# A change to a kernel

A Trainium2 kernel in raw Bass. Each change is traced through the code before it is run; then its result is given, and at the end why.

## The inputs

From the reference program:

~~~python
kernel_name = 'mk_decoder_postln_d1_seqx_r8_c48b53'
~~~

The reference program's inputs, by name, type and shape:

~~~text
x: float32 [64, 64, 256]
ctx_2048: float32 [64, 64, 256]
itok_BxS_0_1023: int32 [64, 64]
L0_attn_Wq: float32 [256, 2048]
L0_attn_Wk: float32 [256, 2048]
L0_attn_Wv: float32 [256, 2048]
L0_attn_Wproj: float32 [2048, 256]
L0_attn_q_rms_w: float32 [128]
L0_attn_k_rms_w: float32 [128]
L0_attn_subln_w: float32 [128]
L0_xattn_W_kvc: float32 [256, 64]
L0_xattn_W_dq: float32 [256, 96]
L0_xattn_W_uq: float32 [96, 2048]
L0_xattn_W_qr: float32 [96, 1024]
L0_xattn_W_uk: float32 [64, 2048]
L0_xattn_W_kr: float32 [64, 64]
L0_xattn_W_uv: float32 [64, 2048]
L0_xattn_W_o: float32 [2048, 256]
L0_ffn_w_gate: float32 [1024, 256]
L0_ffn_w_up: float32 [1024, 256]
L0_ffn_w_down: float32 [256, 1024]
~~~

## The kernel

This version passes the check below. Parts that the changes do not touch are left out, as marked.

~~~python
import concourse.bass as bass
from concourse import mybir
from concourse.alu_op_type import AluOpType as ALU
from contextlib import ExitStack
F32 = mybir.dt.float32
BF16 = mybir.dt.bfloat16
I32 = mybir.dt.int32
ACT = mybir.ActivationFunctionType
AX = mybir.AxisListType.X
P = 128
B, T, C = 64, 64, 256
TOK = B * T
H, D = 16, 128
CC = C // P
TILE = 512
NT = TOK // TILE
PB = TILE // P
NB = TOK // P
BT = TILE // T
KVC, QC, R = 64, 96, 64
HP = H // 2
DFF = 1024
FC = DFF // P
EPS = 1e-5
NEG = -1e30
EXP_LN = "natural_log_exp_and_others"
LOOKBACK = 8
MAGIC = 12582912.0
PASSES = ((0, 0), (0, 1), (1, 0))
def wait(eng, sem, count):
    if not isinstance(count, int) or count > 0:
        eng.wait_ge(sem, count)
def high(tile, rows, lo, hi):
    return tile[rows, lo:hi].bitcast(BF16)[:, 1::2]
def slots(eng, slot, heads, inner=NT, lags=4):
    last = heads * inner
    for j in range(inner):
        slot(0, j, j, lambda lag: lag <= j)
    with eng.Fori(1, heads) as h:
        for j in range(inner):
            slot(h, j, h * inner + j, lambda lag: True)
    for j in range(lags - 1):
        slot(heads, j, last + j, lambda lag: lag > j)
def at(tile, i):
    return tile[:, i] if isinstance(i, int) else tile[:, bass.ds(i, 1)].squeeze(1)
def build(nc, a, out):
    ctx = ExitStack()
    with ctx:
        def sem(name):
            return ctx.enter_context(nc.semaphore(name))
        def sb(name, shape, dt, where=ctx):
            return where.enter_context(nc.sbuf_tensor(name, shape, dt))
        X = sb("X", [P, NB, C], F32)
        ident = sb("ident", [P, P], F32)
        eps_col = sb("eps_col", [P, 1], F32)
        with ExitStack() as part:
            self_attention(nc, a, X, ident, eps_col, sem, lambda n, s, d: sb(n, s, d, part), part)
        with ExitStack() as part:
            layer_norm(nc, X, eps_col, sem, lambda n, s, d: sb(n, s, d, part), "ln1")
        with ExitStack() as part:
            cross_attention(nc, a, X, ident, sem, lambda n, s, d: sb(n, s, d, part), part)
        with ExitStack() as part:
            layer_norm(nc, X, eps_col, sem, lambda n, s, d: sb(n, s, d, part), "ln2")
        with ExitStack() as part:
            feed_forward(nc, a, X, ident, sem, lambda n, s, d: sb(n, s, d, part), part)
        with ExitStack() as part:
            layer_norm(nc, X, eps_col, sem, lambda n, s, d: sb(n, s, d, part), "ln3", out)
def self_attention(nc, a, X, ident, eps_col, sem, sb, part):
    W = sb("W", [P, 2, 3, CC, H * D], BF16)
    xT = sb("xT", [P, 2, CC, TOK], BF16)
    Wp = sb("Wp", [P, 2, H, C], BF16)
# ... lines 72 to 77 stand in the diff
        s_st = [sem("s_stage0"), sem("s_stage1")]
        s_hi, s_lo, s_scaled, s_w = sem("s_stage_hi"), sem("s_stage_lo"), sem("s_wproj_scaled"), sem("s_qkw")
        half = TOK // 2
        ROW = CC * H * D
        loads = []
        for i in range(2):
            loads.append((a["xT"].rearrange("(c p) t -> p c t", p=P)[:, :, i * half:(i + 1) * half],
                          [xT[:, k, :, i * half:(i + 1) * half] for k in range(2)], CC))
        for i, n in enumerate(("L0_attn_Wq", "L0_attn_Wk", "L0_attn_Wv")):
            loads.append((a[n].rearrange("(c p) n -> p c n", p=P), [W[:, k, i] for k in range(2)], CC))
        loads.append((a["L0_attn_Wproj"].rearrange("(h p) n -> p h n", p=P), [Wp[:, k] for k in range(2)], H))
        def staged(i):
            return stage[:, i % 2].rearrange("p (c n) -> p c n", c=loads[i][2])
        with nc.Block() as block:
            @block.sync
            def _(sp):
                for i, (src, _, _) in enumerate(loads):
                    if i >= 2:
                        sp.wait_ge(s_lo, i - 1)
                    sp.dma_start(staged(i), src).then_inc(s_st[i % 2], 16)
                    if i == 0:
                        for k, n in enumerate(("q_rms_w", "k_rms_w", "subln_w")):
                            sp.dma_start(qkw[:, k:k + 1], a["L0_attn_" + n].rearrange("(p o) -> p o", o=1)).then_inc(s_const, 16)
                        sp.dma_start(ident[:, :], a["ident"]).then_inc(s_const, 16)
                        sp.dma_start(bias[:, :, :], a["bias"].rearrange("p (h n) -> p h n", h=H)).then_inc(s_const, 16)
                sp.dma_start(X[:, :, :], a["x"].rearrange("(n p) c -> p n c", p=P)).then_inc(s_x, 16)
                sp.wait_ge(s_x, 16)
            @block.scalar
            def _(act):
                for i, (_, dst, _) in enumerate(loads):
                    act.wait_ge(s_st[i % 2], 16 * (i // 2 + 1))
                    if i == len(loads) - 1:
                        act.wait_ge(s_scaled, 1)
                    nc.scalar.activation(dst[0], staged(i), ACT.Copy).then_inc(s_hi, 1)
            @block.vector
# ... lines 113 to 118 stand in the diff
                for i, (_, dst, _) in enumerate(loads):
                    dve.wait_ge(s_st[i % 2], 16 * (i // 2 + 1))
                    if i == len(loads) - 1:
                        nc.vector.tensor_scalar(stage[:, i % 2], stage[:, i % 2], qkw[:, 2:3], None,
                                                ALU.mult).then_inc(s_scaled, 1)
                    dve.wait_ge(s_hi, i + 1)
# ... lines 125 to 153 stand in the diff
            def project(dst, w, h, tok):
                last = None
                for c in range(CC):
                    for i, (u, z) in enumerate(PASSES):
# ... lines 158 to 202 stand in the diff
                    for b in range(PB):
                        last = nc.tensor.matmul(pyP[:, b * P:(b + 1) * P], v[:, vb, b, :], probsT[:, b * P:(b + 1) * P],
                                                start=True, stop=True)
                    last.then_inc(s_y, 1)
                if has(0):
                    wait(pe, s_bias, n)
                    for b in range(PB):
                        for c in range(CC):
                            for i, (u, z) in enumerate(PASSES):
                                last = nc.tensor.matmul(svP[:, b * D:(b + 1) * D],
                                                        xT[:, u, c, j * TILE + b * P:j * TILE + (b + 1) * P],
# ... lines 214 to 316 stand in the diff
    mean, var = sb(tag + "_mean", [P, NB], F32), sb(tag + "_var", [P, NB], F32)
    gap, rstd, shift = sb(tag + "_gap", [P, NB], F32), sb(tag + "_rstd", [P, NB], F32), sb(tag + "_shift", [P, NB], F32)
    s_stats, s_small, s_ln, s_rstd, s_shift = (sem(f"{tag}_{n}") for n in ("stats", "small", "ln", "rstd", "shift"))
    s_dve, s_act, s_out = sem(tag + "_dve"), sem(tag + "_act"), sem(tag + "_out")
    own = PB // 2
    with nc.Block() as block:
        @block.vector
        def _(dve):
            with dve.Fori(0, NT) as j:
                for b in range(PB):
                    nc.vector.bn_stats(at(stats, j * PB + b), at(X, j * PB + b)).then_inc(s_stats, 1)
            dve.wait_ge(s_stats, NB)
            nc.vector.tensor_tensor(mean[:, :], stats[:, :, 1], stats[:, :, 4], ALU.add).then_inc(s_small, 1)
            nc.vector.tensor_tensor(gap[:, :], stats[:, :, 1], stats[:, :, 4], ALU.subtract).then_inc(s_small, 1)
            nc.vector.tensor_tensor(var[:, :], stats[:, :, 2], stats[:, :, 5], ALU.add).then_inc(s_small, 1)
            dve.wait_ge(s_small, 3)
            nc.vector.tensor_scalar(mean[:, :], mean[:, :], 0.5, None, ALU.mult).then_inc(s_small, 1)
            nc.vector.scalar_tensor_tensor(gap[:, :], gap[:, :], 0.25, gap[:, :], ALU.mult, ALU.mult).then_inc(s_small, 1)
            dve.wait_ge(s_small, 5)
            nc.vector.scalar_tensor_tensor(var[:, :], var[:, :], 1.0 / C, gap[:, :], ALU.mult, ALU.add).then_inc(s_small, 1)
            dve.wait_ge(s_rstd, 1)
            nc.vector.scalar_tensor_tensor(shift[:, :], mean[:, :], -1.0, rstd[:, :], ALU.mult, ALU.mult).then_inc(s_shift, 1)
            with dve.Fori(0, NT) as j:
                for b in range(own):
                    x = at(X, j * PB + b)
                    last = nc.vector.tensor_scalar(x, x, mean[:, bass.ds(j * PB + b, 1)], rstd[:, bass.ds(j * PB + b, 1)],
                                                   ALU.subtract, ALU.mult)
                last.then_inc(s_dve, 1)
        @block.scalar
        def _(act):
            nc.scalar.preload_act_table_set(EXP_LN)
            act.wait_ge(s_small, 6)
            nc.scalar.activation(rstd[:, :], var[:, :], ACT.Ln, bias=eps_col[:, :]).then_inc(s_ln, 1)
            act.wait_ge(s_ln, 1)
            nc.scalar.activation(rstd[:, :], rstd[:, :], ACT.Exp, scale=-0.5).then_inc(s_rstd, 1)
            act.wait_ge(s_shift, 1)
            with act.Fori(0, NT) as j:
                for b in range(own, PB):
                    x = at(X, j * PB + b)
                    last = nc.scalar.activation(x, x, ACT.Identity, bias=shift[:, bass.ds(j * PB + b, 1)],
                                                scale=rstd[:, bass.ds(j * PB + b, 1)])
                last.then_inc(s_act, 1)
        if out is not None:
            @block.sync
            def _(sp):
                dst = out.rearrange("(n p) c -> p n c", p=P)
                with sp.Fori(0, NT) as j:
                    sp.wait_ge(s_dve, j + 1)
                    sp.wait_ge(s_act, j + 1)
                    sp.dma_start(dst[:, bass.ds(j * PB, PB), :], X[:, bass.ds(j * PB, PB), :]).then_inc(s_out, 16)
                sp.wait_ge(s_out, 16 * NT)
def cross_attention(nc, a, X, ident, sem, sb, part):
    qc = sb("qc", [P, 2, TOK], BF16)
# ... lines 370 to 372 left out
    WB = sb("WB", [P, 2, HP, C], BF16)
    mask = sb("mask", [P, B, T], F32)
    tabs = sb("tabs", [P, 4, T], F32)
    s_setup = sem("x_setup")
    with ExitStack() as own:
        def tmp(name, shape, dt=F32):
            return own.enter_context(nc.sbuf_tensor(name, shape, dt))
        def ps(name, n=TILE):
            return own.enter_context(nc.psum_tensor(name, [P, n], F32))
# ... lines 382 to 387 left out
        wo = tmp("wo", [P, H, C])
# ... lines 389 to 391 left out
        s_ld, s_ctx = sem("x_loads"), sem("x_ctx")
        n_loads = 16
        with ExitStack() as fold:
            AP_ = fold.enter_context(nc.psum_tensor("foldA", [P, H * KVC], F32))
            BP_ = fold.enter_context(nc.psum_tensor("foldB", [P, HP * C], F32))
            s_A, s_B, s_whi, s_wlo, s_z, s_m = (sem("x_" + n) for n in ("A", "B", "whi", "wlo", "zero", "mask"))
# ... lines 398 to 407 left out
            with nc.Block() as block:
                @block.sync
                def _(sp):
# ... lines 411 to 421 left out
                    for dst, src in loads:
                        sp.dma_start(dst, src).then_inc(s_ld, 16)
# ... lines 424 to 430 left out
                def _(pe):
# ... lines 432 to 435 left out
                    for h in range(H):
                        o = KVC * (h % 2)
                        last = nc.tensor.matmul(BP_[o:o + KVC, (h // 2) * C:(h // 2 + 1) * C], uvT[:, h, :], wo[:, h, :], start=True, stop=True)
                    last.then_inc(s_B, 1)
                @block.scalar
                def _(act):
                    act.wait_ge(s_ld, 13 * 16)
                    act.wait_ge(s_z, 1)
                    for i, (src, dst) in enumerate(splits):
                        if src is foldA:
                            act.wait_ge(s_A, 1)
                        if src is foldB:
                            act.wait_ge(s_B, 1)
                        nc.scalar.activation(dst(0), src, ACT.Copy).then_inc(s_whi, 1)
                @block.vector
                def _(dve):
# ... lines 452 to 454 left out
                    nc.vector.tensor_tensor(mask[:, :, :], segf[:, :].unsqueeze(2).to_broadcast([P, B, T]),
                                            keys[:, :].unsqueeze(1).to_broadcast([P, B, T]), ALU.subtract).then_inc(s_m, 1)
                    dve.wait_ge(s_m, 2)
                    nc.vector.tensor_tensor(mask[:, :, :], mask[:, :, :], mask[:, :, :], ALU.mult).then_inc(s_m, 1)
                    dve.wait_ge(s_m, 3)
                    nc.vector.tensor_scalar(mask[:, :, :], mask[:, :, :], (LOOKBACK / 2) ** 2, NEG, ALU.is_gt, ALU.mult).then_inc(s_m, 1)
                    for i, (src, dst) in enumerate(splits):
                        dve.wait_ge(s_whi, i + 1)
                        nc.vector.tensor_tensor(dst(1), src, dst(0), ALU.subtract).then_inc(s_wlo, 1)
        kvP, krP, ksP, tkP, qcP = ps("kvP"), ps("krP"), ps("ksP"), ps("tkP"), ps("qcP")
        xtP = ps("xtP", CC * TILE)
        n_ = ("chi", "clo", "kv", "kf", "kr", "krr", "kss", "kf2", "khi", "klo", "tk", "tke", "xt", "xhi", "xlo", "qc", "qhi", "qlo", "krs")
        t_ = {n: sem("xp_" + n) for n in n_}
        with nc.Block() as block:
            @block.sync
            def _(sp):
                src = a["ctxT"].rearrange("(c p) t -> p c t", p=P)
                for j in range(NT):
                    if j:
                        sp.wait_ge(t_["clo"], j)
                    sp.dma_start(ctxf[:, :, :], src[:, :, j * TILE:(j + 1) * TILE]).then_inc(s_ctx, 16)
            @block.tensor
            def _(pe):
                for j in range(NT):
                    for c in range(CC):
                        for b in range(PB):
                            if c == 0 and b == 0 and j:
                                pe.wait_ge(t_["xlo"], j)
                            last = nc.tensor.transpose(xtP[:, c * TILE + b * P:c * TILE + (b + 1) * P],
                                                       X[:, j * PB + b, c * P:(c + 1) * P], ident[:, :])
# ... lines 485 to 488 left out
                    for c in range(CC):
                        for i, (u, z) in enumerate(PASSES):
# ... lines 491 to 495 left out
                    for b in range(PB):
                        for c in range(CC):
                            for i, (u, z) in enumerate(PASSES):
# ... lines 499 to 504 left out
                    for c in range(CC):
                        for i, (u, z) in enumerate(PASSES):
# ... lines 507 to 515 left out
            def _(act):
                for j in range(NT):
                    tok = slice(j * TILE, (j + 1) * TILE)
# ... lines 519 to 521 left out
                    nc.scalar.activation(ctxT[:, 0], ctxf[:, :, :], ACT.Copy).then_inc(t_["chi"], 1)
# ... lines 523 to 525 left out
                    nc.scalar.activation(x1T[:, 0], xtP[:, :].rearrange("p (c t) -> p c t", c=CC), ACT.Copy).then_inc(t_["xhi"], 1)
# ... lines 527 to 529 left out
                    nc.scalar.activation(kf[0:KVC, :], kvP[0:KVC, :], ACT.Copy).then_inc(t_["kf"], 1)
                    act.wait_ge(t_["tk"], j + 1)
                    tk = tkP[:, 0:PB * KVC].rearrange("p (b k) -> p b k", b=PB)
                    nc.scalar.activation(KV[0:T, j * PB:(j + 1) * PB, 0:KVC], tk[0:T], ACT.Copy)
                    nc.scalar.activation(KV[T:P, j * PB:(j + 1) * PB, KVC:P], tk[T:P], ACT.Copy).then_inc(t_["tke"], 1)
                    act.wait_ge(t_["qc"], j + 1)
                    nc.scalar.activation(qc[0:QC, 0, tok], qcP[0:QC, :], ACT.Copy).then_inc(t_["qhi"], 1)
                    act.wait_ge(t_["kf2"], j + 1)
                    nc.scalar.activation(kh[:, 0, tok], kf[:, :], ACT.Copy).then_inc(t_["khi"], 1)
            @block.vector
            def _(dve):
                def over_batches(k):
                    return tabs[R:P, k, :].unsqueeze(1).to_broadcast([R, BT, T])
                for j in range(NT):
                    tok = slice(j * TILE, (j + 1) * TILE)
                    dve.wait_ge(t_["chi"], j + 1)
                    nc.vector.tensor_tensor(ctxT[:, 1], ctxf[:, :, :], ctxT[:, 0], ALU.subtract).then_inc(t_["clo"], 1)
                    dve.wait_ge(t_["xhi"], j + 1)
                    nc.vector.tensor_tensor(x1T[:, 1], xtP[:, :].rearrange("p (c t) -> p c t", c=CC), x1T[:, 0], ALU.subtract).then_inc(t_["xlo"], 1)
                    dve.wait_ge(t_["qhi"], j + 1)
                    nc.vector.tensor_tensor(qc[0:QC, 1, tok], qcP[0:QC, :], qc[0:QC, 0, tok], ALU.subtract).then_inc(t_["qlo"], 1)
                    dve.wait_ge(t_["kr"], j + 1)
                    nc.vector.tensor_tensor(kf[R:P, :].rearrange("p (b t) -> p b t", t=T), krP[R:P, :].rearrange("p (b t) -> p b t", t=T),
                                            over_batches(2), ALU.mult).then_inc(t_["krr"], 1)
                    nc.vector.tensor_tensor(ksw[R:P, :].rearrange("p (b t) -> p b t", t=T), ksP[R:P, :].rearrange("p (b t) -> p b t", t=T),
                                            over_batches(3), ALU.mult).then_inc(t_["kss"], 1)
                    dve.wait_ge(t_["kss"], j + 1)
                    nc.vector.tensor_tensor(kf[R:P, :], kf[R:P, :], ksw[R:P, :], ALU.add).then_inc(t_["kf2"], 1)
                    dve.wait_ge(t_["khi"], j + 1)
                    nc.vector.tensor_tensor(kh[:, 1, tok], kf[:, :], kh[:, 0, tok], ALU.subtract).then_inc(t_["klo"], 1)
# ... lines 560 to 562 left out
    scores = sb("x_scores", [P, BT, T], F32)
    probs = sb("x_probs", [P, BT, T], F32)
    probsT = sb("x_probsT", [P, TILE], F32)
    ntop, total, inv = sb("x_ntop", [P, BT], F32), sb("x_total", [P, BT], F32), sb("x_inv", [P, BT], F32)
    oT = sb("oT", [P, TILE], F32)
    oTl = sb("oTl", [P, TILE], BF16)
    def ps(name, n=TILE):
        return part.enter_context(nc.psum_tensor(name, [P, n], F32))
    qP = [ps("xq0"), ps("xq1"), ps("xq2")]
    sP, ptP, oP = ps("xsP"), ps("xptP"), ps("xoP")
    projP = ps("xprojP", PB * C)
    s_q, s_s, s_pt, s_o, s_proj = (sem("c_" + n) for n in ("q", "s", "pt", "o", "proj"))
    s_rot, s_qh, s_ql, s_bias, s_top, s_exp, s_inv, s_norm = (sem("c_" + n) for n in ("rot", "qh", "ql", "bias", "top", "exp", "inv", "norm"))
    s_pte, s_oa, s_ov, s_ol, s_acc = (sem("c_" + n) for n in ("pte", "oa", "ov", "ol", "acc"))
# ... lines 577 to 581 left out
    with nc.Block() as block:
        @block.tensor
        def _(pe):
            def slot(g, j, n, has):
                if has(0):
                    wait(pe, s_rot, n)
                    for k in range(3):
                        for i, (u, z) in enumerate(PASSES):
                            last = nc.tensor.matmul(qP[k][:, :], at(WQ[:, u, :, k], g), qc[:, z, j * TILE:(j + 1) * TILE],
                                                    start=(i == 0), stop=(i == 2))
                        last.then_inc(s_q, 1)
                if has(1):
                    wait(pe, s_ql, n)
                    wait(pe, s_bias, n - 1)
                    jj, s = (j - 1) % NT, (j - 1) % 2
                    flat = qh[:, s].rearrange("p b i t -> p (b i t)")
                    for b in range(BT):
                        key = slice(jj * TILE + b * T, jj * TILE + (b + 1) * T)
                        for i, (u, z) in enumerate(PASSES):
                            q_part = flat[:, b * P:(b + 1) * P].bitcast(BF16)[:, 1::2] if u == 0 else qhl[:, s, b * P:(b + 1) * P]
                            last = nc.tensor.matmul(sP[:, b * T:(b + 1) * T], q_part, kh[:, z, key], start=(i == 0), stop=(i == 2))
                    last.then_inc(s_s, 1)
                if has(2):
                    wait(pe, s_norm, n - 1)
                    wait(pe, s_pte, n - 2)
                    for b in range(PB):
                        last = nc.tensor.transpose(ptP[:, b * P:(b + 1) * P], probs[:, 2 * b:2 * b + 2, :].rearrange("p b s -> p (b s)"), ident[:, :])
                    last.then_inc(s_pt, 1)
                if has(3):
                    wait(pe, s_ol, n - 2)
                    wait(pe, s_acc, n - 3)
                    wb = [at(WB[:, z], g if j >= 3 else g - 1) for z in range(2)]
                    for b in range(PB):
                        for i, (u, z) in enumerate(PASSES):
                            o_part = high(oT, slice(None), b * P, (b + 1) * P) if u == 0 else oTl[:, b * P:(b + 1) * P]
                            last = nc.tensor.matmul(projP[:, b * C:(b + 1) * C], o_part, wb[z], start=(i == 0), stop=(i == 2))
                    last.then_inc(s_proj, 1)
                if has(2):
                    wait(pe, s_pte, n - 1)
                    wait(pe, s_oa, n - 2)
                    wait(pe, s_ov, n - 2)
                    jj = (j - 2) % NT
                    for b in range(PB):
                        last = nc.tensor.matmul(oP[:, b * P:(b + 1) * P], KV[:, jj * PB + b, :], probsT[:, b * P:(b + 1) * P], start=True, stop=True)
# ... lines 626 to 628 left out
        def _(act):
            def slot(g, j, n, has):
                if has(2):
                    wait(act, s_pt, n - 1)
                    wait(act, s_o, n - 2)
                    nc.scalar.activation(probsT[:, :], ptP[:, :], ACT.Copy).then_inc(s_pte, 1)
                if has(1):
                    wait(act, s_top, n)
                    wait(act, s_inv, n - 1)
                    wait(act, s_pt, n - 1)
                    for b in range(BT):
                        last = nc.scalar.activation(probs[:, b, :], scores[:, b, :], ACT.Exp, bias=ntop[:, b:b + 1], accum_out=total[:, b:b + 1])
                    last.then_inc(s_exp, 1)
                if has(2):
                    wait(act, s_o, n - 1)
                    for dst, src in out_parts(0):
                        last = nc.scalar.activation(dst, src, ACT.Copy)
# ... lines 646 to 649 left out
        def _(dve):
            def slot(g, j, n, has):
                s = j % 2
                if has(2):
                    wait(dve, s_exp, n - 1)
                    nc.vector.reciprocal(inv[:, :], total[:, :]).then_inc(s_inv, 1)
                if has(0):
                    def cut(ap):
                        return ap.rearrange("p (b t) -> p b t", b=BT)
                    def tab(k, lo, hi):
                        return tabs[lo:hi, k, :].unsqueeze(1).to_broadcast([hi - lo, BT, T])
                    for i in range(2):
                        wait(dve, s_q, 3 * n + i + 1)
                        if i == 0:
                            wait(dve, s_s, n - 1)
                        nc.vector.tensor_tensor(qh[:, s, :, i, :], cut(qP[i][:, :]), tab(0, 0, P), ALU.mult)
                    wait(dve, s_q, 3 * n + 3)
                    wait(dve, s_qh, n)
                    nc.vector.tensor_tensor(turn[R:P, 0], cut(qP[2][R:P, :]), tab(1, R, P), ALU.mult)
                    nc.vector.tensor_tensor(turn[R:P, 1], cut(qP[2][0:R, :]), tab(1, 0, R), ALU.mult).then_inc(s_rot, 1)
                    wait(dve, s_rot, n + 1)
                    rope = qh[R:P, s].rearrange("p b i t -> p i b t")
                    nc.vector.tensor_tensor(rope, rope, turn[R:P, :, :, :], ALU.add).then_inc(s_qh, 1)
                if has(1):
                    jj = (j - 1) % NT
                    wait(dve, s_s, n)
                    nc.vector.tensor_tensor(scores[:, :, :], sP[:, :].rearrange("p (b s) -> p b s", b=BT), mask[:, jj * BT:(jj + 1) * BT, :], ALU.add).then_inc(s_bias, 1)
                    wait(dve, s_bias, n)
                    nc.vector.tensor_reduce(ntop[:, :], scores[:, :, :], AX, ALU.max, negate=True).then_inc(s_top, 1)
                if has(3):
                    acc = X[:, ((j - 3) % NT) * PB:((j - 3) % NT + 1) * PB, :]
                    wait(dve, s_proj, n - 2)
                    wait(dve, s_acc, n - 3)
                    nc.vector.tensor_tensor(acc, projP[:, :].rearrange("p (b c) -> p b c", b=PB), acc, ALU.add).then_inc(s_acc, 1)
                if has(2):
                    wait(dve, s_o, n - 1)
                    for dst, src in out_parts(KVC):
                        last = nc.vector.tensor_copy(dst, src)
# ... lines 688 to 690 left out
        def _(pool):
            def slot(g, j, n, has):
                if has(2):
                    wait(pool, s_inv, n - 1)
                    nc.gpsimd.tensor_tensor(probs[:, :, :], probs[:, :, :], inv[:, :].unsqueeze(2).to_broadcast([P, BT, T]), ALU.mult).then_inc(s_norm, 1)
                if has(3):
                    wait(pool, s_oa, n - 2)
                    wait(pool, s_ov, n - 2)
                    wait(pool, s_proj, n - 3)
                    nc.gpsimd.tensor_tensor(oTl[:, :], oT[:, :], high(oT, slice(None), 0, TILE), ALU.subtract).then_inc(s_ol, 1)
                if has(0):
                    s = j % 2
                    wait(pool, s_qh, n + 1)
                    wait(pool, s_s, n - 1)
                    flat = qh[:, s].rearrange("p b i t -> p (b i t)")
                    nc.gpsimd.tensor_tensor(qhl[:, s, :], flat, flat.bitcast(BF16)[:, 1::2], ALU.subtract).then_inc(s_ql, 1)
            slots(pool, slot, HP)
def feed_forward(nc, a, X, ident, sem, sb, part):
    wg, wu, wd = sb("wg", [P, CC, DFF], BF16), sb("wu", [P, CC, DFF], BF16), sb("wd", [P, FC, C], BF16)
# ... lines 710 to 715 left out
    with ExitStack() as own:
        def tmp(name, shape, dt=F32):
            return own.enter_context(nc.sbuf_tensor(name, shape, dt))
        wf = [tmp("wgf", [P, CC, DFF]), tmp("wuf", [P, CC, DFF]), tmp("wdf", [P, FC, C])]
        wq = [wg, wu, wd]
        ones = tmp("onesf", [P, P])
        sums = tmp("wsums", [P, 3])
        winv, xinv = tmp("winv", [P, 3]), tmp("xinv", [P, NB])
        xs, xq = tmp("xs", [P, NB, C]), tmp("xq", [P, NB, C], BF16)
        sumP = own.enter_context(nc.psum_tensor("wsumP", [P, TILE], F32))
        tP = [own.enter_context(nc.psum_tensor(f"xqP{i}", [P, CC * TILE], BF16)) for i in range(2)]
        s_ld, s_d, s_ones, s_sum, s_sumP, s_t, s_te, s_xq, s_id = (sem("fp_" + n) for n in ("ld", "dve", "ones", "sum", "sumP", "t", "te", "xq", "id"))
        with nc.Block() as block:
# ... lines 729 to 734 left out
            def _(dve):
# ... lines 736 to 740 left out
                nc.vector.memset(ones[:, :], 1.0).then_inc(s_ones, 1)
                nc.vector.memset(magic[:, :], MAGIC)
                nc.vector.tensor_copy(identb[:, :], ident[:, :]).then_inc(s_id, 1)
                then(nc.vector.tensor_reduce(xsc[:, :], X[:, :, :], AX, ALU.max, apply_absolute_value=True))
                then(nc.vector.tensor_scalar(xsc[:, :], xsc[:, :], EPS, 1.0 / 127.0, ALU.max, ALU.mult))
                then(nc.vector.reciprocal(xinv[:, :], xsc[:, :]))
                then(nc.vector.tensor_tensor(xs[:, :, :], X[:, :, :], xinv[:, :].unsqueeze(2).to_broadcast([P, NB, C]), ALU.mult))
                then(nc.vector.tensor_scalar(xs[:, :, :], xs[:, :, :], MAGIC, None, ALU.add))
                nc.vector.tensor_scalar(xq[:, :, :], xs[:, :, :], MAGIC, None, ALU.subtract).then_inc(s_xq, 1)
                dve.wait_ge(s_ld, 3 * 16)
                for k in range(3):
                    nc.vector.tensor_reduce(sums[:, k:k + 1], wf[k][:, :, :].rearrange("p a b -> p (a b)"), AX, ALU.add,
                                            apply_absolute_value=True).then_inc(s_sum, 1)
                dve.wait_ge(s_sumP, 1)
                then(nc.vector.tensor_scalar(wsc[:, :], sumP[:, 0:3], 1.0 / (C * DFF), EPS, ALU.mult, ALU.add))
                then(nc.vector.reciprocal(winv[:, :], wsc[:, :]))
                for k in range(3):
                    then(nc.vector.tensor_scalar(wf[k][:, :, :], wf[k][:, :, :], winv[:, k:k + 1], MAGIC, ALU.mult, ALU.add))
                    then(nc.vector.tensor_scalar(wf[k][:, :, :], wf[k][:, :, :], MAGIC, 1.0, ALU.subtract, ALU.min))
                    nc.vector.tensor_scalar(wq[k][:, :, :], wf[k][:, :, :], -1.0, None, ALU.max)
                nc.vector.tensor_scalar(gsc[:, :], xsc[:, :], wsc[:, 0:1], None, ALU.mult)
                nc.vector.tensor_scalar(usc[:, :], xsc[:, :], wsc[:, 1:2], None, ALU.mult)
            @block.tensor
            def _(pe):
# ... lines 765 to 776 left out
                nc.tensor.matmul(sumP[:, 0:3], ones[:, :], sums[:, :], start=True, stop=True).then_inc(s_sumP, 1)
            @block.scalar
            def _(act):
                for j in range(NT):
                    act.wait_ge(s_t, j + 1)
                    nc.scalar.activation(xqT[:, :, j * TILE:(j + 1) * TILE], tP[j % 2][:, :].rearrange("p (c t) -> p c t", c=CC), ACT.Copy).then_inc(s_te, 1)
    UN = 4
# ... lines 784 to 791 left out
    s_g, s_u, s_t, s_dn = (sem("f_" + n) for n in ("g", "u", "t", "dn"))
    s_sig, s_h, s_max, s_sc, s_inv, s_dsc, s_hm, s_hq, s_te, s_y = (sem("f_" + n) for n in ("sig", "h", "max", "sc", "inv", "dsc", "hm", "hq", "te", "y"))
    with nc.Block() as block:
        @block.tensor
        def _(pe):
            def slot(g, j, n, has):
                if has(0):
                    for w, dst, free, ready in ((wg, gP, s_sig, s_g), (wu, uP, s_h, s_u)):
                        wait(pe, free, n)
                        for f in range(DFF // TILE):
                            for c in range(CC):
                                x = xqT[:, c, n * P:(n + 1) * P] if isinstance(n, int) else xqT[:, c, bass.ds(n * P, P)]
                                last = nc.tensor.matmul(dst[:, f * TILE:(f + 1) * TILE], x, w[:, c, f * TILE:(f + 1) * TILE],
                                                        start=(c == 0), stop=(c == CC - 1))
                        last.then_inc(ready, 1)
                if has(2):
# ... lines 808 to 813 left out
                    wait(pe, s_y, n - 2)
                    for f in range(FC):
                        last = nc.tensor.matmul(dP[:, 0:C], hqT[:, f * P:(f + 1) * P], wd[:, f, :], start=(f == 0), stop=(f == FC - 1))
# ... lines 817 to 819 left out
        def _(act):
            def slot(g, j, n, has):
                if has(0):
                    wait(act, s_g, n + 1)
                    wait(act, s_h, n)
                    nc.scalar.activation(sig[:, :], gP[:, :], ACT.Sigmoid, scale=gsc[:, n:n + 1] if isinstance(n, int) else gsc[:, bass.ds(n, 1)]).then_inc(s_sig, 1)
                if has(1):
                    jj = (j - 1) % UN
                    wait(act, s_inv, n)
                    wait(act, s_hq, n - 1)
                    nc.scalar.activation(hm[:, :], hs[:, :], ACT.Identity, bias=magic[:, :], scale=hinv[:, jj:jj + 1]).then_inc(s_hm, 1)
                    wait(act, s_hm, n)
                    wait(act, s_t, n - 2)
                    nc.scalar.activation(hq[:, (j - 1) % 2, :], hm[:, :], ACT.Copy, bias=-MAGIC).then_inc(s_hq, 1)
            slots(act, slot, NB // UN, UN, 3)
        @block.vector
        def _(dve):
            def slot(g, j, n, has):
                if has(0):
# ... lines 839 to 841 left out
                    nc.vector.scalar_tensor_tensor(hs[:, :], uP[:, :], usc[:, n:n + 1] if isinstance(n, int) else usc[:, bass.ds(n, 1)], sig[:, :],
                                                   ALU.mult, ALU.mult).then_inc(s_h, 1)
                    wait(dve, s_h, n + 1)
                    nc.vector.tensor_reduce(hsc[:, j:j + 1], hs[:, :], AX, ALU.max, apply_absolute_value=True).then_inc(s_max, 1)
                    wait(dve, s_max, n + 1)
                    nc.vector.tensor_scalar(hsc[:, j:j + 1], hsc[:, j:j + 1], EPS, 1.0 / 127.0, ALU.max, ALU.mult).then_inc(s_sc, 1)
                    wait(dve, s_sc, n + 1)
                    nc.vector.reciprocal(hinv[:, j:j + 1], hsc[:, j:j + 1]).then_inc(s_inv, 1)
                    nc.vector.tensor_scalar(dsc[:, j:j + 1], hsc[:, j:j + 1], wsc[:, 2:3], None, ALU.mult).then_inc(s_dsc, 1)
                if has(2):
                    jj = (j - 2) % UN
# ... lines 853 to 858 left out
                    nc.vector.scalar_tensor_tensor(x, dP[:, 0:C], dsc[:, jj:jj + 1], x, ALU.mult, ALU.add).then_inc(s_y, 1)
            slots(dve, slot, NB // UN, UN, 3)
def constants():
# ... lines 862 to 866 left out
    bias = np.where(dist >= 0, -dist[:, None, :].transpose(1, 0, 2) * slopes[:, None, None], NEG)
    bias = np.where(same, bias, NEG).transpose(1, 0, 2).reshape(P, H * P)
# ... lines 869 to 872 left out
    one, scale = np.ones((KVC, T)), 1.0 / np.sqrt(D + R)
# ... lines 874 to 904 left out
~~~

## The check

Each version is built for the chip and then run in the instruction-level simulator with its race detector on. The run must end, and the outputs must be finite and agree with the reference within bounds. A version can fail by a data race, a semaphore race, a deadlock, NaN or inf, wrong values, a read of memory that it has not written, or a refusal by the build. The simulator fills memory that was never written with NaN and refuses most reads of bytes that still belong to an earlier tile. The race detector takes semaphore waits and drains, with what follows from them, as order. Queue order serves between TensorE's matmuls and transposes, except in the row-tile case below; on another engine it does not order a compute instruction's write after an earlier compute instruction's read, whatever the distance. It also counts as data races, when nothing orders them, two engines on one PSUM bank and 32-partition quadrant, reads included; two matmuls from different row tiles of one tiling mode into one bank and quadrant; and two Pool instructions in which different Q7 cores both read or both write the same 16 partitions, the cores being counted from each operand's start partition. A wait on an engine's compute instruction covers its earlier compute instructions. Most reads of SBUF or PSUM bytes last written under another tensor's name are refused, padding included.

## Change 1, to the kernel above

~~~diff
--- before.py
+++ after.py
@@ -72,6 +72,7 @@
     bias = sb("bias", [P, H, P], F32)
     qkw = sb("qkw", [P, 4], F32)
     ones = sb("ones", [P, P], BF16)
+    eps_qy = sb("eps_qy", [P, 2, 2 * PB], F32)
     with ExitStack() as own:
         stage = own.enter_context(nc.sbuf_tensor("stage", [P, 2, 2 * CC * TOK // 4], F32))
         s_const, s_x = sem("s_const"), sem("s_x")
@@ -113,6 +114,7 @@
             def _(dve):
                 nc.vector.memset(ones[:, :], 1.0)
                 nc.vector.memset(eps_col[:, :], EPS)
+                nc.vector.memset(eps_qy[:, :, :], EPS)
                 dve.wait_ge(s_const, 5 * 16)
                 nc.vector.scalar_tensor_tensor(qkw[:, 3:4], qkw[:, 0:1], D ** -0.5, qkw[:, 1:2],
                                                ALU.mult, ALU.mult).then_inc(s_w, 1)
@@ -125,29 +127,26 @@
                     nc.vector.tensor_tensor(dst[1], staged(i), dst[0], ALU.subtract).then_inc(s_lo, 1)
     q_sq, k_sq, y_sq = sb("q_sq", [P, TILE], F32), sb("k_sq", [P, TILE], F32), sb("y_sq", [P, TILE], F32)
     q_sql, k_sql, y_sql = sb("q_sql", [P, TILE], BF16), sb("k_sql", [P, TILE], BF16), sb("y_sql", [P, TILE], BF16)
-    rq, rk, ry = sb("rq", [P, TILE], F32), sb("rk", [P, TILE], F32), sb("ry", [P, TILE], F32)
-    qn, kn, yn = sb("qn", [P, TILE], F32), sb("kn", [P, TILE], F32), sb("yn", [P, TILE], F32)
-    ynl = sb("ynl", [P, TILE], BF16)
+    q, rk, kn = sb("q", [P, 2, TILE], F32), sb("rk", [P, TILE], F32), sb("kn", [P, TILE], F32)
+    y, yl = sb("y", [P, TILE], F32), sb("yl", [P, TILE], BF16)
     VB = 4
     v = sb("v", [P, VB, PB, D], F32)
     scores = sb("scores", [P, PB, P], F32)
     probs = sb("probs", [P, PB, P], F32)
     probsT = sb("probsT", [P, TILE], F32)
-    top, total, inv = sb("top", [P, PB], F32), sb("total", [P, PB], F32), sb("inv", [P, PB], F32)
+    ntop, total = sb("ntop", [P, PB], F32), sb("total", [P, PB], F32)
+    mean_sq, r = sb("mean_sq", [P, 2 * PB], F32), sb("r", [P, 2 * PB], F32)
     def ps(name, n=TILE):
         return part.enter_context(nc.psum_tensor(name, [P, n], F32))
-    qP, kP, qssP, kssP, svP, pyP = ps("qP"), ps("kP"), ps("qssP"), ps("kssP"), ps("svP"), ps("pyP")
+    qP, kP, kssP, svP, pyP, qyssP = ps("qP"), ps("kP"), ps("kssP"), ps("svP"), ps("pyP"), ps("qyssP")
     projP = ps("projP", PB * C)
-    yssP = projP[:, 0:TILE]
     s_q, s_k, s_v, s_s, s_pt, s_y, s_proj = (sem("a_" + n) for n in ("q", "k", "v", "s", "pt", "y", "proj"))
     s_qss, s_kss, s_yss = sem("a_qss"), sem("a_kss"), sem("a_yss")
     s_qsq, s_ksq, s_ysq = sem("a_qsq"), sem("a_ksq"), sem("a_ysq")
     s_qsql, s_ksql, s_ysql = sem("a_qsql"), sem("a_ksql"), sem("a_ysql")
-    s_qln, s_kln, s_yln = sem("a_qln"), sem("a_kln"), sem("a_yln")
-    s_rq, s_rk, s_ry = sem("a_rq"), sem("a_rk"), sem("a_ry")
-    s_qn, s_kn, s_yn, s_ynl = sem("a_qn"), sem("a_kn"), sem("a_yn"), sem("a_ynl")
-    s_ve, s_pte, s_bias, s_top, s_sub, s_exp = (sem("a_" + n) for n in ("ve", "pte", "bias", "top", "sub", "exp"))
-    s_total, s_inv, s_norm, s_acc = sem("a_total"), sem("a_inv"), sem("a_norm"), sem("a_acc")
+    s_kln, s_rk, s_kn, s_mean, s_rln, s_r = (sem("a_" + n) for n in ("kln", "rk", "kn", "mean", "rln", "r"))
+    s_qe, s_ve, s_ye, s_yl, s_pte = (sem("a_" + n) for n in ("qe", "ve", "ye", "yl", "pte"))
+    s_bias, s_top, s_exp, s_eps, s_acc = (sem("a_" + n) for n in ("bias", "top", "exp", "eps", "acc"))
     with nc.Block() as block:
         @block.tensor
         def _(pe):
@@ -158,45 +157,54 @@
                         last = nc.tensor.matmul(dst[:, :], W[:, u, w, c, bass.ds(h * D, D)], xT[:, z, c, tok],
                                                 start=(c == 0 and i == 0), stop=(c == CC - 1 and i == 2))
                 return last
-            def square_sum(dst, sq, low):
-                nc.tensor.matmul(dst, ones[:, :], high(sq, slice(None), 0, TILE), start=True, stop=False)
-                return nc.tensor.matmul(dst, ones[:, :], low[:, :], start=False, stop=True)
+            def row_square_sums(col, sq, low):
+                last = None
+                for b in range(PB):
+                    for i, part_ in enumerate((high(sq, slice(None), b * P, (b + 1) * P), low[:, b * P:(b + 1) * P])):
+                        last = nc.tensor.matmul(qyssP[:, col + b:col + b + 1], part_, ones[:, 0:1], start=(i == 0), stop=(i == 1))
+                return last
             def slot(h, j, n, has):
                 tok = slice(j * TILE, (j + 1) * TILE)
                 if has(0):
-                    wait(pe, s_qn, n)
+                    wait(pe, s_qe, n)
                     project(qP, 0, h, tok).then_inc(s_q, 1)
                     wait(pe, s_kn, n)
                     project(kP, 1, h, tok).then_inc(s_k, 1)
+                if has(3):
+                    wait(pe, s_ysql, n - 2)
+                    wait(pe, s_mean, n - 1)
+                    row_square_sums(PB, y_sq, y_sql).then_inc(s_yss, 1)
                 if has(1):
-                    wait(pe, s_qn, n)
+                    wait(pe, s_qe, n)
                     wait(pe, s_kn, n)
                     wait(pe, s_ve, n)
                     for b in range(PB):
                         blk = slice(b * P, (b + 1) * P)
-                        last = nc.tensor.matmul(svP[:, blk], qn[:, blk], kn[:, blk], start=True, stop=True)
+                        last = nc.tensor.matmul(svP[:, blk], q[:, (j - 1) % 2, blk], kn[:, blk], start=True, stop=True)
                     last.then_inc(s_s, 1)
                 if has(2):
-                    wait(pe, s_norm, n - 1)
-                    wait(pe, s_yn, n - 2)
+                    wait(pe, s_exp, n - 1)
+                    wait(pe, s_ye, n - 2)
                     for b in range(PB):
                         last = nc.tensor.transpose(pyP[:, b * P:(b + 1) * P], probs[:, b, :], ident[:, :])
                     last.then_inc(s_pt, 1)
                 if has(3):
-                    wait(pe, s_ynl, n - 2)
+                    wait(pe, s_yl, n - 2)
                     wait(pe, s_acc, n - 3)
                     wp = [at(Wp[:, z], h if j >= 3 else h - 1) for z in range(2)]
                     for b in range(PB):
                         for i, (u, z) in enumerate(PASSES):
-                            y_part = high(yn, slice(None), b * P, (b + 1) * P) if u == 0 else ynl[:, b * P:(b + 1) * P]
+                            y_part = high(y, slice(None), b * P, (b + 1) * P) if u == 0 else yl[:, b * P:(b + 1) * P]
                             last = nc.tensor.matmul(projP[:, b * C:(b + 1) * C], y_part, wp[z],
                                                     start=(i == 0), stop=(i == 2))
                     last.then_inc(s_proj, 1)
                 if has(0):
                     wait(pe, s_qsql, n + 1)
-                    square_sum(qssP[:, :], q_sq, q_sql).then_inc(s_qss, 1)
+                    wait(pe, s_mean, n)
+                    row_square_sums(0, q_sq, q_sql).then_inc(s_qss, 1)
                     wait(pe, s_ksql, n + 1)
-                    square_sum(kssP[:, :], k_sq, k_sql).then_inc(s_kss, 1)
+                    nc.tensor.matmul(kssP[:, :], ones[:, :], high(k_sq, slice(None), 0, TILE), start=True, stop=False)
+                    nc.tensor.matmul(kssP[:, :], ones[:, :], k_sql[:, :], start=False, stop=True).then_inc(s_kss, 1)
                 if has(2):
                     wait(pe, s_pte, n - 1)
                     vb = (j - 2) % VB
@@ -214,103 +222,116 @@
                                                         W[:, z, 2, c, bass.ds(h * D, D)],
                                                         start=(c == 0 and i == 0), stop=(c == CC - 1 and i == 2))
                     last.then_inc(s_v, 1)
-                if has(2):
-                    wait(pe, s_ysql, n - 1)
-                    wait(pe, s_acc, n - 2)
-                    square_sum(yssP, y_sq, y_sql).then_inc(s_yss, 1)
             slots(pe, slot, H)
         @block.scalar
         def _(act):
-            def rsqrt_mean(r, ss, ready, count, s_ln, s_r):
-                wait(act, ready, count)
-                nc.scalar.activation(r[:, :], ss, ACT.Ln, bias=eps_col[:, :], scale=1.0 / D).then_inc(s_ln, 1)
-                wait(act, s_ln, count)
-                nc.scalar.activation(r[:, :], r[:, :], ACT.Exp, scale=-0.5).then_inc(s_r, 1)
             def slot(h, j, n, has):
-                if has(3):
-                    wait(act, s_yn, n - 3)
-                    rsqrt_mean(ry, yssP, s_yss, n - 2, s_yln, s_ry)
                 if has(0):
                     wait(act, s_q, n + 1)
+                    wait(act, s_qss, n)
                     nc.scalar.activation(q_sq[:, :], qP[:, :], ACT.Square).then_inc(s_qsq, 1)
+                    wait(act, s_s, n - 1)
+                    nc.scalar.activation(q[:, j % 2, :], qP[:, :], ACT.Copy).then_inc(s_qe, 1)
                     wait(act, s_k, n + 1)
+                    wait(act, s_kss, n)
                     nc.scalar.activation(k_sq[:, :], kP[:, :], ACT.Square).then_inc(s_ksq, 1)
+                if has(1) or has(3):
+                    cols = slice(0 if has(1) else PB, 2 * PB if has(3) else PB)
+                    wait(act, s_mean, n)
+                    if has(2):
+                        wait(act, s_bias, n - 1)
+                    wait(act, s_acc, n - 3)
+                    nc.scalar.activation(r[:, cols], mean_sq[:, cols], ACT.Ln).then_inc(s_rln, 1)
+                    wait(act, s_rln, n)
+                    nc.scalar.activation(r[:, cols], r[:, cols], ACT.Exp, scale=-0.5).then_inc(s_r, 1)
                 if has(2):
                     wait(act, s_pt, n - 1)
+                    wait(act, s_y, n - 2)
                     nc.scalar.activation(probsT[:, :], pyP[:, :], ACT.Copy).then_inc(s_pte, 1)
-                if has(0):
-                    wait(act, s_qn, n)
-                    rsqrt_mean(rq, qssP[:, :], s_qss, n + 1, s_qln, s_rq)
+                if has(1):
+                    wait(act, s_top, n)
+                    wait(act, s_pt, n - 1)
+                    wait(act, s_eps, n - 1)
+                    for b in range(PB):
+                        last = nc.scalar.activation(probs[:, b, :], scores[:, b, :], ACT.Exp, bias=ntop[:, b:b + 1], accum_out=total[:, b:b + 1])
+                    last.then_inc(s_exp, 1)
+                if has(0):
+                    wait(act, s_kss, n + 1)
+                    wait(act, s_kn, n)
+                    nc.scalar.activation(rk[:, :], kssP[:, :], ACT.Ln, bias=eps_col[:, :], scale=1.0 / D).then_inc(s_kln, 1)
+                    wait(act, s_kln, n + 1)
+                    nc.scalar.activation(rk[:, :], rk[:, :], ACT.Exp, scale=-0.5).then_inc(s_rk, 1)
                 if has(2):
                     wait(act, s_y, n - 1)
+                    wait(act, s_yss, n - 2)
                     nc.scalar.activation(y_sq[:, :], pyP[:, :], ACT.Square).then_inc(s_ysq, 1)
-                if has(0):
-                    wait(act, s_kn, n)
-                    rsqrt_mean(rk, kssP[:, :], s_kss, n + 1, s_kln, s_rk)
-                if has(1):
-                    wait(act, s_sub, n)
-                    wait(act, s_pt, n - 1)
-                    nc.scalar.activation(probs[:, :, :], scores[:, :, :], ACT.Exp).then_inc(s_exp, 1)
+                    wait(act, s_proj, n - 2)
+                    nc.scalar.activation(y[:, :], pyP[:, :], ACT.Copy).then_inc(s_ye, 1)
             nc.scalar.preload_act_table_set(EXP_LN)
             slots(act, slot, H)
         @block.vector
         def _(dve):
             def slot(h, j, n, has):
                 if has(1):
-                    wait(dve, s_rk, n)
-                    nc.vector.scalar_tensor_tensor(kn[:, :], kP[:, :], qkw[:, 3:4], rk[:, :], ALU.mult, ALU.mult).then_inc(s_kn, 1)
                     wait(dve, s_v, n)
                     nc.vector.tensor_copy(v[:, (j - 1) % VB], svP[:, :].rearrange("p (b d) -> p b d", b=PB)).then_inc(s_ve, 1)
-                if has(2):
-                    wait(dve, s_exp, n - 1)
-                    nc.vector.tensor_reduce(total[:, :], probs[:, :, :], AX, ALU.add).then_inc(s_total, 1)
-                    wait(dve, s_total, n - 1)
-                    nc.vector.reciprocal(inv[:, :], total[:, :]).then_inc(s_inv, 1)
-                if has(3):
-                    wait(dve, s_ry, n - 2)
-                    nc.vector.tensor_tensor(yn[:, :], pyP[:, :], ry[:, :], ALU.mult).then_inc(s_yn, 1)
-                if has(0):
-                    wait(dve, s_ksq, n + 1)
-                    wait(dve, s_kss, n)
-                    nc.vector.tensor_tensor(k_sql[:, :], k_sq[:, :], high(k_sq, slice(None), 0, TILE), ALU.subtract).then_inc(s_ksql, 1)
+                if has(1) or has(3):
+                    cols = slice(0 if has(1) else PB, 2 * PB if has(3) else PB)
+                    if has(1):
+                        wait(dve, s_qss, n)
+                    if has(3):
+                        wait(dve, s_yss, n - 2)
+                        wait(dve, s_eps, n - 2)
+                    wait(dve, s_rln, n - 1)
+                    nc.vector.scalar_tensor_tensor(mean_sq[:, cols], qyssP[:, cols], 1.0 / D, eps_qy[:, (j - 1) % 2, cols],
+                                                   ALU.mult, ALU.add).then_inc(s_mean, 1)
                 if has(1):
                     row = at(bias, h if j >= 1 else h - 1)
                     wait(dve, s_s, n)
-                    nc.vector.tensor_tensor(scores[:, :, :], svP[:, :].rearrange("p (b s) -> p b s", b=PB),
-                                            row.unsqueeze(1).to_broadcast([P, PB, P]), ALU.add).then_inc(s_bias, 1)
+                    wait(dve, s_r, n)
+                    wait(dve, s_exp, n - 1)
+                    for b in range(PB):
+                        last = nc.vector.scalar_tensor_tensor(scores[:, b, :], svP[:, b * P:(b + 1) * P], r[:, b:b + 1], row, ALU.mult, ALU.add)
+                    last.then_inc(s_bias, 1)
                     wait(dve, s_bias, n)
-                    nc.vector.tensor_reduce(top[:, :], scores[:, :, :], AX, ALU.max).then_inc(s_top, 1)
+                    nc.vector.tensor_reduce(ntop[:, :], scores[:, :, :], AX, ALU.max, negate=True).then_inc(s_top, 1)
                 if has(3):
                     jj = (j - 3) % NT
-                    acc = X[:, jj * PB:(jj + 1) * PB, :]
                     wait(dve, s_proj, n - 2)
+                    wait(dve, s_r, n)
                     wait(dve, s_acc, n - 3)
-                    nc.vector.tensor_tensor(acc, projP[:, :].rearrange("p (b c) -> p b c", b=PB), acc, ALU.add).then_inc(s_acc, 1)
-                if has(0):
-                    wait(dve, s_rq, n + 1)
-                    nc.vector.tensor_tensor(qn[:, :], qP[:, :], rq[:, :], ALU.mult).then_inc(s_qn, 1)
+                    for b in range(PB):
+                        acc = X[:, jj * PB + b, :]
+                        last = nc.vector.scalar_tensor_tensor(acc, projP[:, b * C:(b + 1) * C], r[:, PB + b:PB + b + 1], acc, ALU.mult, ALU.add)
+                    last.then_inc(s_acc, 1)
+                if has(1):
+                    wait(dve, s_exp, n)
+                    wait(dve, s_mean, n)
+                    nc.vector.scalar_tensor_tensor(eps_qy[:, (j - 1) % 2, PB:2 * PB], total[:, :], EPS, total[:, :], ALU.mult, ALU.mult).then_inc(s_eps, 1)
+                if has(0):
+                    wait(dve, s_rk, n + 1)
+                    wait(dve, s_s, n)
+                    nc.vector.scalar_tensor_tensor(kn[:, :], kP[:, :], qkw[:, 3:4], rk[:, :], ALU.mult, ALU.mult).then_inc(s_kn, 1)
             slots(dve, slot, H)
         @block.gpsimd
         def _(pool):
+            def low_part(dst, src):
+                return nc.gpsimd.tensor_tensor(dst[:, :], src[:, :], high(src, slice(None), 0, TILE), ALU.subtract)
             def slot(h, j, n, has):
-                if has(2):
-                    wait(pool, s_inv, n - 1)
-                    nc.gpsimd.tensor_tensor(probs[:, :, :], probs[:, :, :], inv[:, :].unsqueeze(2).to_broadcast([P, PB, P]), ALU.mult).then_inc(s_norm, 1)
                 if has(3):
-                    wait(pool, s_yn, n - 2)
+                    wait(pool, s_ysq, n - 2)
+                    wait(pool, s_yss, n - 3)
+                    low_part(y_sql, y_sq).then_inc(s_ysql, 1)
+                    wait(pool, s_ye, n - 2)
                     wait(pool, s_proj, n - 3)
-                    nc.gpsimd.tensor_tensor(ynl[:, :], yn[:, :], high(yn, slice(None), 0, TILE), ALU.subtract).then_inc(s_ynl, 1)
+                    low_part(yl, y).then_inc(s_yl, 1)
                 if has(0):
                     wait(pool, s_qsq, n + 1)
                     wait(pool, s_qss, n)
-                    nc.gpsimd.tensor_tensor(q_sql[:, :], q_sq[:, :], high(q_sq, slice(None), 0, TILE), ALU.subtract).then_inc(s_qsql, 1)
-                if has(1):
-                    wait(pool, s_top, n)
-                    nc.gpsimd.tensor_tensor(scores[:, :, :], scores[:, :, :], top[:, :].unsqueeze(2).to_broadcast([P, PB, P]), ALU.subtract).then_inc(s_sub, 1)
-                if has(2):
-                    wait(pool, s_ysq, n - 1)
-                    wait(pool, s_yss, n - 2)
-                    nc.gpsimd.tensor_tensor(y_sql[:, :], y_sq[:, :], high(y_sq, slice(None), 0, TILE), ALU.subtract).then_inc(s_ysql, 1)
+                    low_part(q_sql, q_sq).then_inc(s_qsql, 1)
+                    wait(pool, s_ksq, n + 1)
+                    wait(pool, s_kss, n)
+                    low_part(k_sql, k_sq).then_inc(s_ksql, 1)
             slots(pool, slot, H)
 def layer_norm(nc, X, eps_col, sem, sb, tag, out=None):
     stats = sb(tag + "_stats", [P, NB, 6], F32)
~~~

### Trace

Step 1. Hunks in order.
- `eps_qy` is added: SBUF, 2x8 floats per partition, live for the whole part.
- A DVE memset of `eps_qy` is added to the setup block.
- Buffers: `rq`, `ry`, `qn`, `yn`, `ynl`, `top`, `inv` go; `q` (2 slots), `y`, `yl`, `ntop`, `mean_sq`, `r` come. PSUM: `qssP` and the alias `yssP` go; `qyssP` comes.
- Semaphores: new `s_mean`, `s_rln`, `s_r`, `s_qe`, `s_ye`, `s_yl`, `s_eps`; eleven old ones go.
- PE: `row_square_sums` yields one column per block; the y sums move to the front of lag 3; waits are renamed.
- ACT: it copies q and y raw, computes `r` for q and y together, and takes Exp with `bias=ntop` and `accum_out`.
- DVE: `mean_sq`, scaled scores, scaled accumulation, `eps_qy` update, `kn` moved last.
- Pool: four `low_part` calls.

Step 2. Space. PSUM: `qP, kP, kssP, svP, pyP, qyssP` take six banks and `projP` (1024 floats) two, eight in all. In SBUF the twelve KiB of `rq..yn` become ten KiB (`q` 4, `rk` 2, `kn` 2, `y` 2), so usage falls. Both fit.

Step 3. Algebra. Q normalisation is a factor per query. `svP` has queries on partitions, since `q[.., blk]` is stationary, so `r[:, b:b+1]` scales the right rows. `row_square_sums` makes the squares stationary [D, 128 tokens] against `ones[:, 0:1]`, giving [128 tokens, 1] in column `col + b`, the same layout. Y is now unnormalised by `total`. Since y/total divided by sqrt(mean((y/total)^2)+EPS) equals y/sqrt(mean(y^2)+EPS*total^2), the update `total*EPS*total` is the right epsilon, and the factor commutes with the projection. Its operands `projP` and `r[:, PB+b]` both have tokens on partitions. The values agree.

Step 4. Counters. `slots` gives n=0..7, then 8..127, then 128, 129, 130. `s_mean`, `s_rln`, `s_r` rise in every slot n=1..130, so they equal n. At n=129 and 130, `has(1)` is false, `has(3)` true, and cols is 4:8. Lag-1 counters (`s_s, s_bias, s_top, s_exp, s_eps, s_ve`) equal n up to 128; lag-2 (`s_pt, s_pte, s_y, s_ysq, s_ye`) equal n-1; lag-3 (`s_yss, s_ysql, s_yl, s_proj, s_acc`) equal n-2; lag-0 equal n+1. At n=129 ACT's `wait(act, s_bias, n - 1)` asks 128, which is reached; at 130 `has(2)` is false and skips it. Every wait has one engine incrementing its semaphore.

Step 5. Can PE write `qyssP` while DVE reads it? In slot n PE writes y columns after `s_mean >= n-1`, then q columns after `s_mean >= n`. DVE's read in slot n waits `s_qss n` (PE slot n-1) and `s_yss n-2` (PE slot n). At n=5 the order is q sums of slot 4, y sums of slot 5, DVE read giving mean 5, q sums of slot 5. At n=1 there are no y sums and only 0:4 is read. At 129 the y sums wait for mean 128. No overlap exists. `start=True` clears bits for the bank, but each two-matmul group is finished before the next opens, and clearing bits keeps the data of other columns.

Step 6. Is the `eps_qy` slot the right one? Slot n reads index (j-1)%2 for item n-3, written in slot n-2 at (j-3)%2, the same parity, with `wait(dve, s_eps, n - 2)`. At n=128 (j=0) index is 1, matching slot 126 (j=6, index 5%2=1). The later write in slot n waits `s_mean n`, so the read of those bytes has ended. Columns 0:4 hold EPS from the setup memset, made on DVE in the earlier block; eps_col relies on the same kind of block boundary, whose barrier is not printed.

Step 7. `mean_sq` and `r`. DVE overwrites `mean_sq` after `s_rln n-1`, and ACT reads after `s_mean n`. ACT overwrites `r` after `s_bias n-1` (scores of n-1) and `s_acc n-3` (accumulation of slot n-1). The Exp in place waits `s_rln n`. DVE waits `s_r n` before both uses. For n=1 and 2 columns 4:8 are neither written nor read; n=3 writes them first. These accesses are closed.

Step 8. `q` and `qP`. ACT's copy into `q[:, j % 2]` waits `s_s n-1`, PE's read of item n-2, same parity. PE rewrites `qP` after `s_qe n`, which covers the earlier Square. `q_sq` is rewritten after `s_qss n`; Pool's read is behind it through `s_qsql`. `q_sql` has `s_qss n`.

Step 9. K path. `kP` is rewritten after `s_kn n`. ACT Square and DVE both read this bank; they are separated by ksq, ksql, kss, rk. `kn` is written after `s_s n`, and PE's read of item n-1 is that very increment. Who protects `kssP`? PE's slot n write follows `s_kn n`, which follows `s_rk n`, thus ACT's Ln of slot n-1. `rk` is rewritten after `s_kn n`.

Step 10. Softmax. `scores` and `ntop` are rewritten after `s_exp n-1`; the reduce waits `s_bias n`; Exp waits `s_top n`. `probs` waits `s_pt n-1`, the transpose of item n-2 in slot n. `total` waits `s_eps n-1`. PE writes value products into `svP` after `s_bias n`, and scores after `s_ve n`. Masked elements give exp of about -1e30, zero, and total is at least one, so Ln sees a positive number.

Step 11. Y path. Transposes into `pyP` wait `s_ye n-2`, ACT's last read from slot n-1. `probsT` waits `s_y n-2`. `y_sq` is rewritten after `s_yss n-2`, PE's sums of item n-3 in slot n; Pool's read precedes them by `s_ysql`. `y` waits `s_proj n-2`, behind `s_yl`. Pool's outputs wait `s_yss n-3` and `s_proj n-3`. `v` slot (j-1)%4 was last read in PE slot n-3, ahead of `s_v n`. `projP` rewrites wait `s_acc n-3`.

Step 12. Does slot n close a wait cycle? DVE: v copy (PE n-1), mean (PE y sums, needing Pool's first item from ACT n-1), scores (ACT's r, needing mean). ACT after r waits `s_pt n-1`; PE reaches the transposes once `s_ve n` and `s_s n` pass. Exp needs top. PE goes on to proj (Pool `s_yl`), q sums (mean n), k sums (Pool). ACT's rk then follows, and DVE's kn last. PE's V product needs bias n, already made. `s_proj n-2` needs nothing from later in DVE's slot. The order is acyclic; slots 0 and 130 only drop items.

Step 13. Operand rules. Every new `scalar_tensor_tensor` has at most one PSUM tensor, all operands start at partition 0, scalars are fp32 [P,1], and Pool touches SBUF only with equal partition ranges. The changed matmul pairs are bf16 with bf16, or fp32 `q` with fp32 `kn`. PSUM outputs stay in one bank, `projP` pieces being 256 floats.

Step 14. No fault was found. The riskiest new access is DVE's read of the shared `qyssP` bank against PE's two groups of writes; `wait(pe, s_mean, n)` before the q sums and `wait(pe, s_mean, n - 1)` before the y sums close it, with `s_qss n` and `s_yss n-2` on the reader. What remains is unseen builder behaviour, so the forecast is a pass.

Verdict before the run: it passes the check (chance of passing: 88 in 100).

### Result

The version passed the check.

## Why change 1 passed

A near version deadlocked:

~~~text
DeadlockException: Deadlock detected!
simulate(): machine quiescent with 5 timeline(s) still parked — deadlock:
  The program has branches, so an instruction said to be still to come may never run.
  Core 0: ACT is stuck at I-2326 (EventSemaphore, just before kernel.py:243): a_bias (Sem135) is 128 and must be >= 129. Everything found on this core that adds to it has run; DVE I-2806 (TensorScalarPtr, kernel.py:293) is the last in program order.
[cut]
~~~

From that version to this one:

~~~diff
--- before.py
+++ after.py
@@ -239,5 +239,6 @@
                     cols = slice(0 if has(1) else PB, 2 * PB if has(3) else PB)
                     wait(act, s_mean, n)
-                    wait(act, s_bias, n - 1)
+                    if has(2):
+                        wait(act, s_bias, n - 1)
                     wait(act, s_acc, n - 3)
                     nc.scalar.activation(r[:, cols], mean_sq[:, cols], ACT.Ln).then_inc(s_rln, 1)
~~~

The riskiest place is the drain tail of the merged `r` block on ACT. `has(1) or has(3)` keeps it running through n=130, while `s_bias` is raised only under `has(1)`, so it stops at 128. The rule comes from the code: `slots` calls the tail with `lag > j`. Slot 129 has lags 2 and 3, and slot 130 has lag 3 only.

The near version waited `wait(act, s_bias, n - 1)` unconditionally. At n=130 that asks for 129. Its message says exactly this: `a_bias` "is 128 and must be >= 129", with everything that adds to it already run.

In the passing version `if has(2):` skips the wait at n=130. At n=129 the wait asks for 128, which is reached. Skipping also loses no protection. At 130 `cols` is 4:8, while the scores read `r[:, b:b+1]`, columns 0:4, and the last such read is in slot 128. The reader of columns 4:8 is held by `wait(act, s_acc, n - 3)`.

The other new sharing, `qyssP`, is ordered by PE's waits on `s_mean` and DVE's waits on `s_qss` and `s_yss`.

On a chip. No chip run of this version is shown, and a pass in the simulator leaves that open.

The trace in hindsight. The forecast was right. Step 4 decided it: it ran `wait(act, s_bias, n - 1)` at 129 and 130 and found 128 sufficient and then skipped, the very point where the near version stops. Step 12 has a false detail: "PE reaches the transposes once `s_ve n` and `s_s n` pass". PE raises `s_s` itself; before the transposes it waits `s_exp` at n-1 and `s_ye` at n-2. Both come from earlier slots, so no cycle follows. Step 13 says that the scalars of every new `scalar_tensor_tensor` are fp32 [P,1]; those of the `mean_sq` and `eps_qy` updates are the immediates `1.0 / D` and `EPS`, which does not change the verdict. Step 6 rested on a block boundary not printed for the `eps_qy` memset; the pass settles that doubt for the simulator. The recounted buffers, semaphores and `v` slots of the other steps hold.

To carry over. When pipeline stages with different lags are merged into one block, evaluate each of its waits in every drain slot against the final count of the semaphore, and check that a guard which skips a wait leaves no live reader unprotected.
